# Embedding gather, pairwise dot products and a three-layer scoring tower

A Trainium2 kernel in raw Bass, and a series of changes to it. Each change is traced through the code, then its result is given.

The kernel scores a batch in tiles of 128 rows: gpsimd gathers 27 embedding rows per sample, the tensor engine transposes them in seven quads, and the scalar and vector engines split each quad into a high and a low part for three-pass matmuls. Pair dot products go from `p_prod` to `prod`, through `pairs_dram`, and come back into `inter`, so the pair part of layer 1 for one tile runs inside the next tile. Layers 2 and 3 of a tile also run one or two tiles later, through `hid1`, `p_hid1_t`, `p_hid2` and `y`. The sync queue moves ids, weights, pairs and results, and in the last tile gpsimd takes the first `LATE` pair loads. Counting semaphores alone order the five queues, most waits naming a total that grows with the tile number.

## The inputs

The reference program's inputs, by name, type and shape:

~~~text
dense_ctx: float32 [2048, 16]
ids: int32 [2048, 27]
tbl_0: float32 [12500, 128]
tbl_1: float32 [1250, 128]
tbl_2: float32 [12500, 128]
tbl_3: float32 [12500, 128]
tbl_4: float32 [1250, 128]
tbl_5: float32 [1000, 128]
tbl_6: float32 [1000, 128]
tbl_7: float32 [125000, 128]
tbl_8: float32 [1000, 128]
tbl_9: float32 [1000, 128]
tbl_10: float32 [1000, 128]
tbl_11: float32 [1000, 128]
tbl_12: float32 [1000, 128]
tbl_13: float32 [1250, 128]
tbl_14: float32 [1000, 128]
tbl_15: float32 [1000, 128]
tbl_16: float32 [12500, 128]
tbl_17: float32 [1000, 128]
tbl_18: float32 [1250, 128]
tbl_19: float32 [1000, 128]
tbl_20: float32 [1250, 128]
tbl_21: float32 [1000, 128]
tbl_22: float32 [12500, 128]
tbl_23: float32 [12500, 128]
tbl_24: float32 [1000, 128]
tbl_25: float32 [12500, 128]
tbl_26: float32 [1000, 128]
W_top1: float32 [3823, 512]
b_top1: float32 [512]
W_top2: float32 [512, 256]
b_top2: float32 [256]
W_top3: float32 [256, 1]
~~~

## The kernel

This version passes the check below.

~~~python
from contextlib import ExitStack
import concourse.bass as bass
from concourse import mybir
F32 = mybir.dt.float32
F32R = mybir.dt.float32r
I32 = mybir.dt.int32
ACT = mybir.ActivationFunctionType
ALU = mybir.AluOpType
P = 128
def pair_layout(features, ctx_rows):
    deltas = (features - 1) // 2
    per_chunk = features // 3
    first_pair = features * P
    first_ctx = first_pair + features * (features - 1) // 2
    room = P - per_chunk * deltas
    ctx_in_chunk = [min(room, ctx_rows), ctx_rows - min(room, ctx_rows), 0]
    rows, taken = [], 0
    for c in range(3):
        rows.append([first_ctx + taken + k for k in range(ctx_in_chunk[c])])
        taken += ctx_in_chunk[c]
        for i in range(c * per_chunk, (c + 1) * per_chunk):
            for delta in range(1, deltas + 1):
                a, b = sorted((i, (i + delta) % features))
                rows[c].append(first_pair + a * features - a * (a + 1) // 2 + b - a - 1)
    return rows, ctx_in_chunk
def dlrm_tower(nc, ids, tables, ctx_t, w_dense, w_pairs, b1_t, w2, b2, w3, eye, out):
    B, NF = ids.shape
    D = tables[0].shape[1]
    HID1 = w_dense.shape[1]
    HID2 = w2.shape[1]
    TILES = B // P
    CTX = ctx_t.shape[0]
    assert D == P and B % P == 0 and TILES % 2 == 0 and NF % 3 == 0 and NF % 2 == 1
    assert HID1 == 512 and HID2 <= 512 and HID1 % P == 0
    pair_rows, ctx_in_chunk = pair_layout(NF, CTX)
    DELTAS = (NF - 1) // 2
    ROWS_I = NF // 3
    K_PAIR = [len(r) for r in pair_rows]
    CHUNKS = NF + 3
    C1 = HID1 // P
    QUADS = [list(range(f, min(f + 4, NF))) for f in range(0, NF, 4)]
    NQ = len(QUADS)
    QUARTERS = 4
    SLOTS = P // QUARTERS
    GROUPS = P // QUARTERS
    NB = 2
    BATCH_G = GROUPS // NB
    WRAP = DELTAS
    WIDE = NF + WRAP
    STAGES = 4
    ids_t = ids.rearrange("(t p) f -> t p f", p=P)
    out_t = out.rearrange("(t p) o -> t p o", p=P)
    pairs_d = nc.dram_tensor("pairs_dram", [QUARTERS, SLOTS, WIDE, GROUPS], F32, kind="Internal")
    pairs_rows = pairs_d.ap().rearrange("s r c g -> (s r) c g")
    with ExitStack() as ctx:
        def sb(name, shape, dt=F32):
            return ctx.enter_context(nc.sbuf_tensor(name, shape, dt))
        def pb(name, shape):
            return ctx.enter_context(nc.psum_tensor(name, shape, F32))
        def sem(name):
            return ctx.enter_context(nc.semaphore(name))
        w1_high = sb("w1_high", [P, CHUNKS, HID1], F32R)
        w1_low = sb("w1_low", [P, CHUNKS, HID1], F32R)
        w2_high = sb("w2_high", [P, C1, HID2], F32R)
        w2_low = sb("w2_low", [P, C1, HID2], F32R)
        b1_sb = sb("b1_sb", [P, C1])
        b2_rows = sb("b2_rows", [P, HID2])
        w3_rows = sb("w3_rows", [P, HID2])
        identity = sb("identity", [P, P])
        w_stage = sb("w_stage", [P, STAGES, HID1])
        idx = sb("idx", [P, 2, NF], I32)
        gathered = sb("gathered", [P, NF, D])
        emb = sb("emb", [P, P, NF])
        emb_high = sb("emb_high", [P, NF, P], F32R)
        emb_low = sb("emb_low", [P, NF, P], F32R)
        emb_high_f32 = emb_high[:].bitcast(F32)
        prod = sb("prod", [P, NF, GROUPS])
        inter = sb("inter", [P, 3, P])
        inter_high = sb("inter_high", [P, 3, P], F32R)
        inter_low = sb("inter_low", [P, 3, P], F32R)
        inter_high_f32 = inter_high[:].bitcast(F32)
        hid1 = sb("hid1", [P, HID1])
        hid1_t = hid1[:].rearrange("p (c b) -> p c b", c=C1)
        hid1_high = sb("hid1_high", [P, C1, P], F32R)
        hid1_low = sb("hid1_low", [P, C1, P], F32R)
        hid1_high_f32 = hid1_high[:].bitcast(F32)
        hid2 = sb("hid2", [P, HID2])
        y = sb("y", [P, 2, 1])
        p_hid1 = [pb(f"p_hid1_{k}", [P, HID1]) for k in range(2)]
        p_quad = [pb(f"p_quad_{k}", [P, 4, P]) for k in range(2)]
        p_prod = [pb(f"p_prod_{k}", [P, 512]) for k in range(2)]
        p_hid1_t = pb("p_hid1_t", [P, C1, P])
        p_hid2 = pb("p_hid2", [P, 512])
        consts_loaded = sem("consts_loaded")
        w_loaded = [sem(f"w_loaded_{k}") for k in range(STAGES)]
        ids_loaded = [sem(f"ids_loaded_{k}") for k in range(2)]
        quad_gathered = [sem(f"quad_gathered_{q}") for q in range(NQ)]
        prod_stored = sem("prod_stored")
        pairs_loaded = sem("pairs_loaded")
        last_pairs_loaded = sem("last_pairs_loaded")
        y_stored = sem("y_stored")
        quads_free = sem("quads_free")
        steps_reached = sem("steps_reached")
        quad_transposed = sem("quad_transposed")
        quad_used = sem("quad_used")
        prod_bank_done = sem("prod_bank_done")
        hid1_done = sem("hid1_done")
        hid1_transposed = sem("hid1_transposed")
        hid2_done = sem("hid2_done")
        w_high_done = sem("w_high_done")
        quad_copied = sem("quad_copied")
        prod_copied_act = sem("prod_copied_act")
        inter_high_done = sem("inter_high_done")
        hid1_relu_done = sem("hid1_relu_done")
        hid1_high_done = sem("hid1_high_done")
        zeroed = sem("zeroed")
        w_low_done = sem("w_low_done")
        quad_low_done = sem("quad_low_done")
        prod_copied_dve = sem("prod_copied_dve")
        inter_low_done = sem("inter_low_done")
        hid1_copied = sem("hid1_copied")
        hid1_low_done = sem("hid1_low_done")
        hid2_step = sem("hid2_step")
        y_ready = sem("y_ready")
        def wait(eng, s, value, carrier=None):
            if not isinstance(value, int) or value > 0:
                eng.wait_ge(s, value)
                if carrier is not None and not isinstance(value, int):
                    eng.sem_inc(carrier, 1)
        W1_CHUNKS = [("w1", c, P if c < NF else K_PAIR[c - NF]) for c in range(CHUNKS)]
        W2_PAIRS = [("w2", c, P) for c in range(0, C1, 2)]
        STAGED = W1_CHUNKS + W2_PAIRS
        pair_base = [sum(K_PAIR[:c]) for c in range(3)]
        PAIR_DMAS = 3 * QUARTERS + sum(1 for n in ctx_in_chunk if n)
        STORES = 2
        ALL_PARTS = [(c, s) for c in range(3) for s in range(QUARTERS)]
        LATE = 4
        CONSTS = 4
        def product_copy(b):
            src = p_prod[b][:, 0:BATCH_G * NF].rearrange("p (g c) -> p g c", c=NF)
            return prod[:, :, b * BATCH_G:(b + 1) * BATCH_G].rearrange("p c g -> p g c"), src
        def load_pairs(eng, parts, loaded):
            for c, s in parts:
                lo, i0 = ctx_in_chunk[c], c * ROWS_I
                src = bass.AP(pairs_d, ((s * SLOTS + i0) * WIDE + i0 + 1) * GROUPS,
                              [[(WIDE + 1) * GROUPS, ROWS_I], [GROUPS, DELTAS], [1, GROUPS]])
                eng.dma_start(inter[lo:lo + ROWS_I * DELTAS, c, s * GROUPS:(s + 1) * GROUPS],
                              src).then_inc(loaded, 16)
        block = ctx.enter_context(nc.Block())
        @block.sync
        def _(sp):
            def load_ids(t, par):
                sp.dma_start(idx[:, par, :], ids_t[t]).then_inc(ids_loaded[par], 16)
            def load_weight(n):
                kind, c, rows = STAGED[n]
                wait(sp, w_low_done, n - STAGES + 1, steps_reached)
                slot = n % STAGES
                if kind == "w1" and c < NF:
                    src, dst = w_dense[c * P:(c + 1) * P, :], w_stage[:, slot, :]
                elif kind == "w1":
                    src = w_pairs[pair_base[c - NF]:pair_base[c - NF] + rows, :]
                    dst = w_stage[0:rows, slot, :]
                else:
                    src = w2.rearrange("(c p) n -> p c n", p=P)[:, c:c + 2, :]
                    dst = w_stage[:, slot, :].rearrange("p (c n) -> p c n", c=2)
                sp.dma_start(dst, src).then_inc(w_loaded[slot], 16)
            def pairs_round_trip(t, parts):
                wait(sp, prod_copied_act, t + 1, steps_reached)
                wait(sp, prod_copied_dve, t + 1, steps_reached)
                wait(sp, pairs_loaded, t * (PAIR_DMAS * 16), steps_reached)
                sp.dma_start(pairs_rows[:, 0:NF, :], prod[:]).then_inc(prod_stored, 16)
                sp.dma_start(pairs_rows[:, NF:WIDE, :], prod[:, 0:WRAP, :]).then_inc(prod_stored, 16)
                wait(sp, inter_low_done, t, steps_reached)
                k = 0
                for c in range(3):
                    n = ctx_in_chunk[c]
                    if n:
                        sp.dma_start(inter[0:n, c, :],
                                     ctx_t[k:k + n, bass.ds(t * P, P)]).then_inc(pairs_loaded, 16)
                        k += n
                wait(sp, prod_stored, (t + 1) * (STORES * 16), steps_reached)
                load_pairs(sp, parts, pairs_loaded)
            def store_y(t, par):
                wait(sp, y_ready, t + 1, steps_reached)
                sp.dma_start(out_t[t], y[:, par, :]).then_inc(y_stored, 16)
            load_ids(0, 0)
            sp.dma_start(identity[:], eye).then_inc(consts_loaded, 16)
            for n in range(STAGES):
                load_weight(n)
            load_ids(1, 1)
            sp.dma_start(b1_sb[:], b1_t).then_inc(consts_loaded, 16)
            sp.dma_start(b2_rows[:], b2.partition_broadcast(P)).then_inc(consts_loaded, 16)
            sp.dma_start(w3_rows[:], w3.partition_broadcast(P)).then_inc(consts_loaded, 16)
            for n in range(STAGES, len(STAGED)):
                load_weight(n)
            def tile(t, par, more=True, parts=ALL_PARTS):
                if more:
                    wait(sp, quad_transposed, (t + 1) * NQ, steps_reached)
                    load_ids(t + 2, par)
                pairs_round_trip(t, parts)
            sp.wait_ge(zeroed, 1)
            tile(0, 0)
            with sp.Fori(0, TILES // 2 - 2) as i:
                for k in range(2):
                    tile(2 * i + 1 + k, (1 + k) % 2)
                    store_y(2 * i + k, k % 2)
            for t in range(TILES - 3, TILES - 1):
                tile(t, t % 2, more=t + 2 < TILES)
                store_y(t - 1, (t - 1) % 2)
            tile(TILES - 1, (TILES - 1) % 2, more=False, parts=ALL_PARTS[LATE:])
            store_y(TILES - 2, (TILES - 2) % 2)
            store_y(TILES - 1, (TILES - 1) % 2)
            sp.wait_ge(y_stored, TILES * 16)
        @block.gpsimd
        def _(pool):
            def gathers(t, par, loads):
                wait(pool, ids_loaded[par], loads * 16, quads_free)
                for q, quad in enumerate(QUADS):
                    wait(pool, quad_transposed, (t - 1) * NQ + q + 1, quads_free)
                    for f in quad:
                        pool.indirect_dma_start(
                            gathered[:, f, :], None, tables[f],
                            bass.IndirectOffsetOnAxis(ap=idx[:, par, f:f + 1], axis=0),
                        ).then_inc(quad_gathered[q], 16)
            gathers(0, 0, 1)
            gathers(1, 1, 1)
            with pool.Fori(1, TILES // 2) as i:
                for k in range(2):
                    gathers(2 * i + k, k, i + 1)
            pool.wait_ge(inter_low_done, TILES - 1)
            pool.wait_ge(prod_stored, TILES * (STORES * 16))
            load_pairs(pool, ALL_PARTS[:LATE], last_pairs_loaded)
        @block.scalar
        def _(act):
            def weight_high(n):
                kind, c, rows = STAGED[n]
                slot = n % STAGES
                act.wait_ge(w_loaded[slot], (n // STAGES + 1) * 16)
                if kind == "w1":
                    dst, src = w1_high[0:rows, c, :], w_stage[0:rows, slot, :]
                else:
                    dst = w2_high[:, c:c + 2, :].rearrange("p c n -> p (c n)")
                    src = w_stage[:, slot, :]
                nc.scalar.activation(dst, src, ACT.Copy).then_inc(w_high_done, 1)
            def quad_copies(t, q, par):
                f0, n = QUADS[q][0], len(QUADS[q])
                bank = p_quad[(par * NQ + q) % 2][:, 0:n, :]
                act.wait_ge(quad_transposed, t * NQ + q + 1)
                wait(act, quad_used, (t - 1) * NQ + q + 1)
                nc.scalar.activation(emb_high[:, f0:f0 + n, :], bank, ACT.Copy)
                if q == 0:
                    wait(act, prod_bank_done, t * NB)
                nc.scalar.activation(emb[:, :, f0:f0 + n].rearrange("p b f -> p f b"), bank,
                                     ACT.Copy).then_inc(quad_copied, 1)
            def copy_products(t):
                act.wait_ge(prod_bank_done, t * NB + 1)
                wait(act, prod_stored, t * (STORES * 16))
                nc.scalar.activation(*product_copy(0), ACT.Copy).then_inc(prod_copied_act, 1)
            def inter_to_high(t, by_gpsimd=0):
                act.wait_ge(pairs_loaded, (t + 1) * (PAIR_DMAS * 16) - by_gpsimd * 16)
                wait(act, last_pairs_loaded, by_gpsimd * 16)
                wait(act, hid1_done, t)
                nc.scalar.activation(inter_high[:], inter[:], ACT.Copy).then_inc(inter_high_done, 1)
            def relu1(t):
                act.wait_ge(hid1_transposed, t + 1)
                for c in range(C1):
                    nc.scalar.activation(hid1_t[:, c, :], p_hid1_t[:, c, :], ACT.Relu,
                                         bias=b1_sb[:, c:c + 1]).then_inc(hid1_relu_done, 1)
                act.wait_ge(hid1_relu_done, (t + 1) * C1)
                wait(act, hid2_done, t)
                nc.scalar.activation(hid1_high[:], hid1_t, ACT.Copy).then_inc(hid1_high_done, 1)
            def tile(t, par, first=False):
                for q in range(NQ):
                    if first:
                        for n in range(4 * q, min(4 * q + 4, NF)):
                            weight_high(n)
                    quad_copies(t, q, par)
                    if q == 4 and not first:
                        inter_to_high(t - 1)
                if first:
                    for n in range(NF, len(STAGED)):
                        weight_high(n)
                copy_products(t)
                if not first:
                    relu1(t - 1)
            act.wait_ge(consts_loaded, CONSTS * 16)
            act.wait_ge(zeroed, 1)
            tile(0, 0, first=True)
            tile(1, 1)
            tile(2, 0)
            with act.Fori(0, TILES // 2 - 2) as i:
                for k in range(2):
                    tile(2 * i + 3 + k, (1 + k) % 2)
            tile(TILES - 1, (TILES - 1) % 2)
            inter_to_high(TILES - 1, by_gpsimd=LATE)
            relu1(TILES - 1)
        @block.vector
        def _(dve):
            def weight_low(n):
                kind, c, rows = STAGED[n]
                slot = n % STAGES
                dve.wait_ge(w_high_done, n + 1)
                if kind == "w1":
                    dst, src = w1_low[0:rows, c, :], w_stage[0:rows, slot, :]
                    high = w1_high[:].bitcast(F32)[0:rows, c, :]
                else:
                    dst = w2_low[:, c:c + 2, :].rearrange("p c n -> p (c n)")
                    src = w_stage[:, slot, :]
                    high = w2_high[:].bitcast(F32)[:, c:c + 2, :].rearrange("p c n -> p (c n)")
                nc.vector.tensor_tensor(dst, src, high, ALU.subtract).then_inc(w_low_done, 1)
            def quad_low(t, q, par):
                f0, n = QUADS[q][0], len(QUADS[q])
                dve.wait_ge(quad_copied, t * NQ + q + 1)
                wait(dve, quad_used, (t - 1) * NQ + q + 1)
                nc.vector.tensor_tensor(emb_low[:, f0:f0 + n, :], p_quad[(par * NQ + q) % 2][:, 0:n, :],
                                        emb_high_f32[:, f0:f0 + n, :], ALU.subtract).then_inc(quad_low_done, 1)
            def copy_products(t):
                dve.wait_ge(prod_bank_done, t * NB + 2)
                wait(dve, prod_stored, t * (STORES * 16))
                nc.vector.tensor_copy(*product_copy(1)).then_inc(prod_copied_dve, 1)
            def inter_to_low(t):
                dve.wait_ge(inter_high_done, t + 1)
                nc.vector.tensor_tensor(inter_low[:], inter[:], inter_high_f32, ALU.subtract).then_inc(inter_low_done, 1)
            def copy_hid1(t, par):
                dve.wait_ge(hid1_done, t + 1)
                wait(dve, hid1_low_done, t)
                nc.vector.tensor_copy(hid1[:], p_hid1[par][:]).then_inc(hid1_copied, 1)
            def hid1_to_low(t):
                dve.wait_ge(hid1_high_done, t + 1)
                nc.vector.tensor_tensor(hid1_low[:], hid1_t, hid1_high_f32, ALU.subtract).then_inc(hid1_low_done, 1)
            def layer3(t, par):
                dve.wait_ge(hid2_done, t + 1)
                nc.vector.tensor_tensor(hid2[:], p_hid2[:, 0:HID2], b2_rows[:], ALU.add).then_inc(hid2_step, 1)
                dve.wait_ge(hid2_step, 2 * t + 1)
                nc.vector.tensor_scalar(hid2[:], hid2[:], 0.0, None, ALU.max).then_inc(hid2_step, 1)
                dve.wait_ge(hid2_step, 2 * t + 2)
                wait(dve, y_stored, (t - 1) * 16)
                nc.vector.tensor_tensor_reduce(out=hid2[:], in0=hid2[:], in1=w3_rows[:], scale=1.0, scalar=0.0,
                                               op0=ALU.mult, op1=ALU.add, accum_out=y[:, par, :]).then_inc(y_ready, 1)
            def tile(t, par, first=False, second=False):
                for q in range(NQ):
                    if first:
                        for n in range(4 * q, min(4 * q + 4, NF)):
                            weight_low(n)
                    quad_low(t, q, par)
                    if first:
                        continue
                    if q == 1 and not second:
                        layer3(t - 2, par)
                    if q == 4:
                        inter_to_low(t - 1)
                    if q == 5:
                        copy_hid1(t - 1, (par + 1) % 2)
                if first:
                    for n in range(NF, len(STAGED)):
                        weight_low(n)
                copy_products(t)
                if not first:
                    hid1_to_low(t - 1)
            for bank in p_prod:
                nc.vector.memset(bank[:], 0.0)
            nc.vector.memset(inter[:], 0.0).then_inc(zeroed, 1)
            dve.wait_ge(zeroed, 1)
            dve.wait_ge(consts_loaded, CONSTS * 16)
            tile(0, 0, first=True)
            tile(1, 1, second=True)
            for t in range(2, 5):
                tile(t, t % 2)
            with dve.Fori(0, TILES // 2 - 3) as i:
                for k in range(2):
                    tile(2 * i + 5 + k, (1 + k) % 2)
            tile(TILES - 1, (TILES - 1) % 2)
            last = TILES - 1
            layer3(last - 1, (last - 1) % 2)
            inter_to_low(last)
            copy_hid1(last, last % 2)
            hid1_to_low(last)
            layer3(last, last % 2)
        @block.tensor
        def _(pe):
            def transpose_quad(t, q, par):
                n = len(QUADS[q])
                pe.wait_ge(quad_gathered[q], (t + 1) * (n * 16))
                wait(pe, quad_low_done, t * NQ + q - 1)
                for k, f in enumerate(QUADS[q]):
                    last = nc.tensor.transpose(p_quad[(par * NQ + q) % 2][:, k, :], gathered[:, f, :], identity[:])
                last.then_inc(quad_transposed, 1)
            def three_passes(dst, high, low, w_high, w_low, start, stop):
                nc.tensor.matmul(dst, high, w_high, start=start, stop=False)
                nc.tensor.matmul(dst, high, w_low, start=False, stop=False)
                return nc.tensor.matmul(dst, low, w_high, start=False, stop=stop)
            def layer1_feature(f, par, first):
                if first:
                    pe.wait_ge(w_low_done, f + 1)
                return three_passes(p_hid1[par][:], emb_high[:, f, :], emb_low[:, f, :],
                                    w1_high[:, f, :], w1_low[:, f, :], f == 0, False)
            def layer1_quad(t, q, par, first):
                if q == 0:
                    wait(pe, hid1_copied, t - 1)
                pe.wait_ge(quad_low_done, t * NQ + q + 1)
                for f in QUADS[q]:
                    last = layer1_feature(f, par, first)
                last.then_inc(quad_used, 1)
            def layer1_pairs(t, par):
                pe.wait_ge(inter_low_done, t + 1)
                for c in range(3):
                    k = K_PAIR[c]
                    last = three_passes(p_hid1[par][:], inter_high[0:k, c, :], inter_low[0:k, c, :],
                                        w1_high[0:k, NF + c, :], w1_low[0:k, NF + c, :], False, c == 2)
                last.then_inc(hid1_done, 1)
            def transpose_hid1(t):
                pe.wait_ge(hid1_copied, t + 1)
                wait(pe, hid1_relu_done, t * C1)
                for c in range(C1):
                    last = nc.tensor.transpose(p_hid1_t[:, c, :], hid1[:, c * P:(c + 1) * P], identity[:])
                last.then_inc(hid1_transposed, 1)
            def layer2(t):
                pe.wait_ge(hid1_low_done, t + 1)
                wait(pe, y_ready, t)
                for c in range(C1):
                    last = three_passes(p_hid2[:, 0:HID2], hid1_high[:, c, :], hid1_low[:, c, :],
                                        w2_high[:, c, :], w2_low[:, c, :], c == 0, c == C1 - 1)
                last.then_inc(hid2_done, 1)
            def pair_products(t, first):
                pe.wait_ge(quad_copied, (t + 1) * NQ)
                if first:
                    pe.wait_ge(zeroed, 1)
                for b in range(NB):
                    if b == 0:
                        wait(pe, prod_copied_act, t)
                    else:
                        wait(pe, prod_copied_dve, t)
                    for k in range(BATCH_G):
                        for s in range(QUARTERS):
                            x = emb[:, s * GROUPS + b * BATCH_G + k, :]
                            last = nc.tensor.matmul(p_prod[b][s * SLOTS:s * SLOTS + NF, k * NF:(k + 1) * NF],
                                                    x, x, start=True, stop=True)
                    last.then_inc(prod_bank_done, 1)
            def tile(t, par, first=False):
                other = (par + 1) % 2
                for q in range(1, NQ):
                    transpose_quad(t, q, par)
                    layer1_quad(t, q - 1, par, first)
                    if q == 5 and not first:
                        layer1_pairs(t - 1, other)
                pair_products(t, first)
                if not first:
                    transpose_hid1(t - 1)
                transpose_quad(t + 1, 0, other)
                layer1_quad(t, NQ - 1, par, first)
                if not first:
                    layer2(t - 1)
            def last_tile(t, par):
                for q in range(1, 5):
                    transpose_quad(t, q, par)
                    if q < 4:
                        layer1_quad(t, q - 1, par, False)
                transpose_quad(t, 5, par)
                layer1_quad(t, 3, par, False)
                layer1_pairs(t - 1, (par + 1) % 2)
                transpose_quad(t, 6, par)
                layer1_quad(t, 4, par, False)
                pair_products(t, False)
                transpose_hid1(t - 1)
                layer1_quad(t, 5, par, False)
                layer1_quad(t, 6, par, False)
                layer2(t - 1)
            pe.wait_ge(consts_loaded, CONSTS * 16)
            transpose_quad(0, 0, 0)
            tile(0, 0, first=True)
            pe.wait_ge(w_low_done, len(STAGED))
            tile(1, 1)
            tile(2, 0)
            with pe.Fori(0, TILES // 2 - 2) as i:
                for k in range(2):
                    tile(2 * i + 3 + k, (1 + k) % 2)
            last_tile(TILES - 1, (TILES - 1) % 2)
            last = TILES - 1
            layer1_pairs(last, last % 2)
            transpose_hid1(last)
            layer2(last)
N_TABLES = 27
def kernel(**inputs):
    import numpy as np
    import concourse.bacc as bacc
    from concourse.bass_utils import run_bass_kernel_spmd
    nc = bacc.Bacc("TRN2", target_bir_lowering=False, num_devices=1)
    w1 = np.asarray(inputs["W_top1"])
    dense_ctx = np.asarray(inputs["dense_ctx"])
    pair_rows, _ = pair_layout(N_TABLES, dense_ctx.shape[1])
    pair_rows = np.array([r for chunk in pair_rows for r in chunk])
    arrays = {
        "ids": np.asarray(inputs["ids"]),
        "ctx_t": np.ascontiguousarray(dense_ctx.T),
        "w_dense": np.ascontiguousarray(w1[:N_TABLES * P]),
        "w_pairs": np.ascontiguousarray(w1[pair_rows]),
        "b1_t": np.ascontiguousarray(np.asarray(inputs["b_top1"]).reshape(-1, P).T),
        "w2": np.asarray(inputs["W_top2"]),
        "b2": np.asarray(inputs["b_top2"]),
        "w3": np.asarray(inputs["W_top3"]).reshape(-1),
        "eye": np.eye(P, dtype=np.float32),
    }
    for f in range(N_TABLES):
        arrays[f"tbl_{f}"] = np.asarray(inputs[f"tbl_{f}"])
    arrays = {k + "_dram": np.ascontiguousarray(v) for k, v in arrays.items()}
    aps = {k[:-5]: nc.dram_tensor(k, v.shape, mybir.dt.from_np(v.dtype), kind="ExternalInput").ap()
           for k, v in arrays.items()}
    out = nc.dram_tensor("out_dram", (dense_ctx.shape[0], 1), F32, kind="ExternalOutput").ap()
    dlrm_tower(nc, aps["ids"], [aps[f"tbl_{f}"] for f in range(N_TABLES)], aps["ctx_t"], aps["w_dense"],
               aps["w_pairs"], aps["b1_t"], aps["w2"], aps["b2"], aps["w3"], aps["eye"], out)
    r = run_bass_kernel_spmd(nc, [arrays], core_ids=[0])
    return r.results[0]["out_dram"]
~~~

## The check

Each version is built for the chip and then run in the instruction-level simulator with its race detector on. The run must end, and the outputs must be finite and agree with the reference within bounds. A version can fail by a data race (a PSUM bank conflict among them), a semaphore race, a deadlock, NaN or inf, wrong values, a read of memory that it has not written, or a refusal by the build. The simulator fills memory that was never written with NaN and refuses most reads of bytes that still belong to an earlier tile.

## Change 1, to the kernel above

~~~diff
--- before.py
+++ after.py
@@ -134,7 +134,7 @@
         PAIR_DMAS = 3 * QUARTERS + sum(1 for n in ctx_in_chunk if n)
         STORES = 2
         ALL_PARTS = [(c, s) for c in range(3) for s in range(QUARTERS)]
-        LATE = 4
+        LATE = 5
         CONSTS = 4
         def product_copy(b):
             src = p_prod[b][:, 0:BATCH_G * NF].rearrange("p (g c) -> p g c", c=NF)
@@ -269,7 +269,7 @@
                 act.wait_ge(hid1_relu_done, (t + 1) * C1)
                 wait(act, hid2_done, t)
                 nc.scalar.activation(hid1_high[:], hid1_t, ACT.Copy).then_inc(hid1_high_done, 1)
-            def tile(t, par, first=False):
+            def tile(t, par, first=False, final=False):
                 for q in range(NQ):
                     if first:
                         for n in range(4 * q, min(4 * q + 4, NF)):
@@ -280,8 +280,10 @@
                 if first:
                     for n in range(NF, len(STAGED)):
                         weight_high(n)
+                if not first and not final:
+                    relu1(t - 1)
                 copy_products(t)
-                if not first:
+                if final:
                     relu1(t - 1)
             act.wait_ge(consts_loaded, CONSTS * 16)
             act.wait_ge(zeroed, 1)
@@ -291,7 +293,7 @@
             with act.Fori(0, TILES // 2 - 2) as i:
                 for k in range(2):
                     tile(2 * i + 3 + k, (1 + k) % 2)
-            tile(TILES - 1, (TILES - 1) % 2)
+            tile(TILES - 1, (TILES - 1) % 2, final=True)
             inter_to_high(TILES - 1, by_gpsimd=LATE)
             relu1(TILES - 1)
         @block.vector
@@ -337,7 +339,7 @@
                 wait(dve, y_stored, (t - 1) * 16)
                 nc.vector.tensor_tensor_reduce(out=hid2[:], in0=hid2[:], in1=w3_rows[:], scale=1.0, scalar=0.0,
                                                op0=ALU.mult, op1=ALU.add, accum_out=y[:, par, :]).then_inc(y_ready, 1)
-            def tile(t, par, first=False, second=False):
+            def tile(t, par, first=False, second=False, final=False):
                 for q in range(NQ):
                     if first:
                         for n in range(4 * q, min(4 * q + 4, NF)):
@@ -349,13 +351,16 @@
                         layer3(t - 2, par)
                     if q == 4:
                         inter_to_low(t - 1)
-                    if q == 5:
+                    if q == 5 and not final:
                         copy_hid1(t - 1, (par + 1) % 2)
                 if first:
                     for n in range(NF, len(STAGED)):
                         weight_low(n)
+                if not first and not final:
+                    hid1_to_low(t - 1)
                 copy_products(t)
-                if not first:
+                if final:
+                    copy_hid1(t - 1, (par + 1) % 2)
                     hid1_to_low(t - 1)
             for bank in p_prod:
                 nc.vector.memset(bank[:], 0.0)
@@ -369,10 +374,10 @@
             with dve.Fori(0, TILES // 2 - 3) as i:
                 for k in range(2):
                     tile(2 * i + 5 + k, (1 + k) % 2)
-            tile(TILES - 1, (TILES - 1) % 2)
+            tile(TILES - 1, (TILES - 1) % 2, final=True)
             last = TILES - 1
+            inter_to_low(last)
             layer3(last - 1, (last - 1) % 2)
-            inter_to_low(last)
             copy_hid1(last, last % 2)
             hid1_to_low(last)
             layer3(last, last % 2)
@@ -438,32 +443,39 @@
                     last.then_inc(prod_bank_done, 1)
             def tile(t, par, first=False):
                 other = (par + 1) % 2
+                if first:
+                    layer1_quad(t, 0, par, first)
                 for q in range(1, NQ):
                     transpose_quad(t, q, par)
-                    layer1_quad(t, q - 1, par, first)
+                    if q > 1 or not first:
+                        layer1_quad(t, q - 1, par, first)
                     if q == 5 and not first:
                         layer1_pairs(t - 1, other)
-                pair_products(t, first)
                 if not first:
                     transpose_hid1(t - 1)
+                pair_products(t, first)
                 transpose_quad(t + 1, 0, other)
                 layer1_quad(t, NQ - 1, par, first)
                 if not first:
                     layer2(t - 1)
             def last_tile(t, par):
-                for q in range(1, 5):
+                for q in range(1, 4):
                     transpose_quad(t, q, par)
-                    if q < 4:
-                        layer1_quad(t, q - 1, par, False)
+                    layer1_quad(t, q - 1, par, False)
+                transpose_quad(t, 4, par)
                 transpose_quad(t, 5, par)
-                layer1_quad(t, 3, par, False)
+                pe.wait_ge(quad_low_done, t * NQ + 4)
+                for f in QUADS[3][:2]:
+                    layer1_feature(f, par, False)
+                transpose_quad(t, 6, par)
+                for f in QUADS[3][2:]:
+                    layer1_feature(f, par, False)
+                pair_products(t, False)
                 layer1_pairs(t - 1, (par + 1) % 2)
-                transpose_quad(t, 6, par)
-                layer1_quad(t, 4, par, False)
-                pair_products(t, False)
+                for q in range(4, NQ - 1):
+                    layer1_quad(t, q, par, False)
                 transpose_hid1(t - 1)
-                layer1_quad(t, 5, par, False)
-                layer1_quad(t, 6, par, False)
+                layer1_quad(t, NQ - 1, par, False)
                 layer2(t - 1)
             pe.wait_ge(consts_loaded, CONSTS * 16)
             transpose_quad(0, 0, 0)
~~~

LATE becomes 5, steady tiles move `transpose_hid1`, `relu1` and `hid1_to_low` ahead of the pair products and their copies, and the first tile is reordered on the tensor engine and the last on the tensor and vector engines. Two things are to be checked: whether every wait in `last_tile` is met by increments not queued behind it on another engine, and whether `pairs_loaded` and `last_pairs_loaded` together cover all writes to `inter`.

`last_tile` issues `transpose_quad(t, 6, par)` under `quad_low_done` >= 7t + 5, raised by `quad_low` at the vector engine's fifth quad. `pair_products(t, False)` needs `quad_copied` >= 7(t + 1), raised before the scalar engine's `copy_products(t)`, and product-copy counts of t, which belong to tile t - 1. `layer1_pairs(t - 1, (par + 1) % 2)` needs `inter_low_done` >= t, again from the fifth quad.

The vector engine then runs `copy_products(t)` and, under `final`, `copy_hid1(t - 1, (par + 1) % 2)`; their `prod_bank_done` and `hid1_done` counts come from tensor work ahead of `transpose_hid1(t - 1)`. `relu1(t - 1)`, `hid1_to_low(t - 1)` and `layer2(t - 1)` follow in that order. In steady tiles `transpose_hid1(t - 1)` needs only the sixth-quad `copy_hid1` and `relu1(t - 2)`. No wait has its increment queued behind it.

With `LATE` at 5, sync issues its context loads and 12 - 5 = 7 pair loads in the last tile, and gpsimd issues 5. `inter_to_high` subtracts 5 * 16 from one total and waits for 5 * 16 on the other, so each load into `inter` is counted once.

Verdict: it passes the check.

Result: the version passed the check.

## Change 2, on top of change 1

~~~diff
--- before.py
+++ after.py
@@ -280,10 +280,8 @@
                 if first:
                     for n in range(NF, len(STAGED)):
                         weight_high(n)
-                if not first and not final:
-                    relu1(t - 1)
                 copy_products(t)
-                if final:
+                if not first:
                     relu1(t - 1)
             act.wait_ge(consts_loaded, CONSTS * 16)
             act.wait_ge(zeroed, 1)
~~~

On the scalar engine `relu1(t - 1)` now follows `copy_products(t)` in every tile after the first, while the vector engine keeps its order. Two things are to be checked: whether the scalar `copy_products` gets `prod_bank_done` without needing the vector engine to pass `hid1_to_low` in that tile, and whether `transpose_hid1` still overwrites `p_hid1_t` only after `relu1` has read it.

`pair_products(t, first)` stands behind `transpose_hid1(t - 1)` on the tensor engine. That transpose needs `hid1_copied` >= t, raised at the vector engine's sixth quad, and `hid1_relu_done` >= 4(t - 1), raised in the scalar engine's previous tile. The products need `quad_copied` >= 7(t + 1), raised ahead of the scalar `copy_products(t)`, and product-copy counts of t, both from tile t - 1.

So `prod_bank_done` reaches 2t + 1 while the vector engine still waits in `hid1_to_low(t - 1)`. The scalar copy runs, `relu1(t - 1)` follows, and `hid1_high_done` reaches t and releases the vector engine.

`transpose_hid1(t)` carries `wait(pe, hid1_relu_done, t * C1)` with `C1` = 4. Each `relu1` reads `p_hid1_t` in four activations that add one each, so 4t is reached only when `relu1(t - 1)` has made its fourth read. The Trainium skill's page "PSUM — Partial Sum Buffer" states that an increment attached to an engine instruction fires on completion. The overwrite therefore follows the reads.

Verdict: it passes the check.

Result: the version passed the check.

## Change 3, on top of change 1

~~~diff
--- before.py
+++ after.py
@@ -134,7 +134,7 @@
         PAIR_DMAS = 3 * QUARTERS + sum(1 for n in ctx_in_chunk if n)
         STORES = 2
         ALL_PARTS = [(c, s) for c in range(3) for s in range(QUARTERS)]
-        LATE = 5
+        LATE = 4
         CONSTS = 4
         def product_copy(b):
             src = p_prod[b][:, 0:BATCH_G * NF].rearrange("p (g c) -> p g c", c=NF)
~~~

LATE goes from 5 to 4, so the last tile's fifth pair load moves from the gpsimd queue to the sync queue. Two things are to be checked: whether the `pairs_loaded` and `last_pairs_loaded` thresholds in `inter_to_high` match the loads each queue issues, and whether every load into `inter` starts only after `prod_stored` and `inter_low_done` permit it.

In the last tile `parts=ALL_PARTS[LATE:]` leaves the sync queue 12 - 4 = 8 pair loads besides its context loads, and `load_pairs(pool, ALL_PARTS[:LATE], last_pairs_loaded)` issues the other 4. With n context loads per tile `PAIR_DMAS` is 12 + n, so `pairs_loaded` ends at 16(TILES(12 + n) - 4), which is the threshold formed with `by_gpsimd` at 4. `last_pairs_loaded` ends at 64, also its threshold. The Trainium skill's page "DMA: Bandwidth & Descriptors" says only a transfer's full 16 means its data landed. Both thresholds equal everything ever issued, so no partial count can satisfy them.

The moved load is part `(1, 0)`. In `pairs_round_trip` it follows `wait(sp, inter_low_done, t, steps_reached)` with t = TILES - 1, and the `prod_stored` wait for 32 * TILES. Gpsimd waits for the same two values. `inter_to_low(TILES - 2)` raises the first, after its own `inter_high_done` wait, so both readers of `inter` have finished. It runs at the vector engine's fifth quad of the last tile and needs none of these loads.

Verdict: it passes the check.

Result: the version passed the check.

## Change 4, on top of change 1

~~~diff
--- before.py
+++ after.py
@@ -293,7 +293,7 @@
             with act.Fori(0, TILES // 2 - 2) as i:
                 for k in range(2):
                     tile(2 * i + 3 + k, (1 + k) % 2)
-            tile(TILES - 1, (TILES - 1) % 2, final=True)
+            tile(TILES - 1, (TILES - 1) % 2)
             inter_to_high(TILES - 1, by_gpsimd=LATE)
             relu1(TILES - 1)
         @block.vector
~~~

The scalar engine's last tile drops `final=True`, so `relu1(t - 1)` runs there before `copy_products(t)`. Two things are to be checked: whether `hid1_transposed` can reach that `relu1` without the scalar engine's `copy_products` of the same tile, and whether the later `prod_copied_act` still lets the last stores of `prod` and the loads into `inter` proceed.

With t = TILES - 1, `relu1(t - 1)` waits for `hid1_transposed` >= t. `transpose_hid1(t - 1)` raises it after `hid1_copied` >= t, which the vector engine raises in `copy_hid1` behind its own `copy_products(t)`. That copy needs `prod_bank_done` >= 2t + 2 and `prod_stored` >= 32t. The tensor engine's `pair_products` waits for `prod_copied_act` >= t and `prod_copied_dve` >= t, both raised in tile t - 1, and for all seven quad copies, which the scalar engine makes before `relu1`. The last stores counted are those of tile t - 1.

`copy_hid1` also needs `hid1_done` >= t from `layer1_pairs(t - 1, (par + 1) % 2)`, which waits only for the fifth-quad `inter_to_low`. Nothing on this chain needs the scalar `copy_products(t)`.

That copy then runs with `prod_bank_done` already past 2t + 1 and raises `prod_copied_act` to TILES. Sync stores `prod`, `prod_stored` reaches 32 * TILES, and both queues load `inter`; their `inter_low_done` >= TILES - 1 was raised at the vector engine's fifth quad. `inter_to_high(TILES - 1, by_gpsimd=LATE)` stands behind that copy on the scalar queue and waits for these loads.

Verdict: it passes the check.

Result: the version passed the check.

## Change 5, on top of change 2

~~~diff
--- before.py
+++ after.py
@@ -134,7 +134,7 @@
         PAIR_DMAS = 3 * QUARTERS + sum(1 for n in ctx_in_chunk if n)
         STORES = 2
         ALL_PARTS = [(c, s) for c in range(3) for s in range(QUARTERS)]
-        LATE = 5
+        LATE = 4
         CONSTS = 4
         def product_copy(b):
             src = p_prod[b][:, 0:BATCH_G * NF].rearrange("p (g c) -> p g c", c=NF)
@@ -269,7 +269,7 @@
                 act.wait_ge(hid1_relu_done, (t + 1) * C1)
                 wait(act, hid2_done, t)
                 nc.scalar.activation(hid1_high[:], hid1_t, ACT.Copy).then_inc(hid1_high_done, 1)
-            def tile(t, par, first=False, final=False):
+            def tile(t, par, first=False):
                 for q in range(NQ):
                     if first:
                         for n in range(4 * q, min(4 * q + 4, NF)):
@@ -291,7 +291,7 @@
             with act.Fori(0, TILES // 2 - 2) as i:
                 for k in range(2):
                     tile(2 * i + 3 + k, (1 + k) % 2)
-            tile(TILES - 1, (TILES - 1) % 2, final=True)
+            tile(TILES - 1, (TILES - 1) % 2)
             inter_to_high(TILES - 1, by_gpsimd=LATE)
             relu1(TILES - 1)
         @block.vector
@@ -337,7 +337,7 @@
                 wait(dve, y_stored, (t - 1) * 16)
                 nc.vector.tensor_tensor_reduce(out=hid2[:], in0=hid2[:], in1=w3_rows[:], scale=1.0, scalar=0.0,
                                                op0=ALU.mult, op1=ALU.add, accum_out=y[:, par, :]).then_inc(y_ready, 1)
-            def tile(t, par, first=False, second=False, final=False):
+            def tile(t, par, first=False, second=False):
                 for q in range(NQ):
                     if first:
                         for n in range(4 * q, min(4 * q + 4, NF)):
@@ -349,16 +349,13 @@
                         layer3(t - 2, par)
                     if q == 4:
                         inter_to_low(t - 1)
-                    if q == 5 and not final:
+                    if q == 5:
                         copy_hid1(t - 1, (par + 1) % 2)
                 if first:
                     for n in range(NF, len(STAGED)):
                         weight_low(n)
-                if not first and not final:
-                    hid1_to_low(t - 1)
                 copy_products(t)
-                if final:
-                    copy_hid1(t - 1, (par + 1) % 2)
+                if not first:
                     hid1_to_low(t - 1)
             for bank in p_prod:
                 nc.vector.memset(bank[:], 0.0)
@@ -372,10 +369,10 @@
             with dve.Fori(0, TILES // 2 - 3) as i:
                 for k in range(2):
                     tile(2 * i + 5 + k, (1 + k) % 2)
-            tile(TILES - 1, (TILES - 1) % 2, final=True)
+            tile(TILES - 1, (TILES - 1) % 2)
             last = TILES - 1
+            layer3(last - 1, (last - 1) % 2)
             inter_to_low(last)
-            layer3(last - 1, (last - 1) % 2)
             copy_hid1(last, last % 2)
             hid1_to_low(last)
             layer3(last, last % 2)
~~~

LATE returns to 4 and the vector engine returns to its original order, with `copy_hid1` at the sixth quad in every tile after the first, while the tensor engine's order stays. Two things are to be checked: whether `last_tile` raises `hid1_done` without needing the vector engine to pass that `copy_hid1`, and whether `layer3(last - 1)` can finish before `inter_to_low(last)`.

In the last tile the vector engine waits in `copy_hid1(t - 1, (par + 1) % 2)` after `quad_low` of the sixth quad, until `hid1_done` >= t. On the tensor engine everything up to `layer1_pairs(t - 1, (par + 1) % 2)` needs `quad_low_done` of at most 7t + 5, for `transpose_quad(t, 6, par)`. The vector engine has raised 7t + 6 by then. `pair_products` needs seven quad copies from the scalar engine, which take no vector work on the sixth or seventh quad, and product-copy counts of t from tile t - 1. `inter_low_done` >= t came at the fifth quad. So `hid1_done` is raised, and each tile's `hid1` is copied once.

`layer3(last - 1, (last - 1) % 2)` waits for `hid2_done` >= last. `layer2(last - 1)` raises it, needing `hid1_low_done` >= last and `y_ready` >= last - 1, both raised inside the vector engine's last tile. The `relu1(last - 1)` on that path precedes the scalar engine's final `inter_to_high`. The `y_stored` wait counts results up to tile last - 3. None needs `inter_to_low(last)`.

Verdict: it passes the check.

Result: the version passed the check.

## Change 6, on top of change 2

~~~diff
--- before.py
+++ after.py
@@ -280,8 +280,10 @@
                 if first:
                     for n in range(NF, len(STAGED)):
                         weight_high(n)
+                if not first and not final:
+                    relu1(t - 1)
                 copy_products(t)
-                if not first:
+                if final:
                     relu1(t - 1)
             act.wait_ge(consts_loaded, CONSTS * 16)
             act.wait_ge(zeroed, 1)
@@ -354,11 +356,8 @@
                 if first:
                     for n in range(NF, len(STAGED)):
                         weight_low(n)
-                if not first and not final:
-                    hid1_to_low(t - 1)
                 copy_products(t)
-                if final:
-                    copy_hid1(t - 1, (par + 1) % 2)
+                if not first:
                     hid1_to_low(t - 1)
             for bank in p_prod:
                 nc.vector.memset(bank[:], 0.0)
~~~

The scalar engine runs `relu1` before `copy_products` in steady tiles, and the vector engine runs `copy_products` then `hid1_to_low` in every tile after the first, without the final-tile `copy_hid1` line. Two things are to be checked: whether `prod_bank_done` reaches both copies without a circular wait, and whether `hid1_copied` is incremented for every tile that `transpose_hid1` waits on.

In a steady tile `transpose_hid1(t - 1)` precedes `pair_products(t, first)` on the tensor engine. It needs `hid1_copied` >= t, raised at the vector engine's sixth quad, and `relu1(t - 2)` from the tile before. The scalar `relu1(t - 1)` can therefore finish, and the products need only quad copies made before it and product copies of tile t - 1. Both `copy_products` calls get their `prod_bank_done` with no circle.

In the last tile, t = TILES - 1, the vector engine runs with `final=True`. `if q == 5 and not final:` skips the copy there, and the diff deletes the other call, so `hid1_copied` stands at TILES - 2. The tensor engine passes `pair_products` and `layer1_pairs` and stops in `transpose_hid1(t - 1)`, which needs TILES - 1.

The scalar engine finishes `copy_products(t)` and stops in `relu1(t - 1)`, where `hid1_transposed` is TILES - 2 against TILES - 1. The vector engine stops in `hid1_to_low(t - 1)`, where `hid1_high_done` is TILES - 2 against TILES - 1. The next increment of `hid1_copied` is `copy_hid1(last, last % 2)`, queued behind that wait. Three engines wait on each other in a circle.

Verdict: it deadlocks.

Result: the version deadlocked.

~~~text
DeadlockException: Deadlock detected!
simulate(): machine quiescent with 13 timeline(s) still parked — deadlock:
  Core 0: ACT waits for PE, PE waits for DVE, DVE waits for ACT.
  The program has branches, so an instruction said to be still to come may never run.
  Core 0: ACT is stuck at I-1131 (Activation, kernel.py:267): hid1_transposed (Sem124) is 14 and must be >= 15. PE I-3392 (Matmult, kernel.py:417) would add 1, but comes 4 instructions after I-3388, where PE is stuck; 1 more instruction would add to it.
  Core 0: PE is stuck at I-3388 (EventSemaphore, just before kernel.py:417): hid1_copied (Sem137) is 14 and must be >= 15. DVE I-1596 (TensorCopy, k
~~~
